# A change to a kernel

A Trainium2 kernel in raw Bass. Each change is traced through the code before it is run; then its result is given, and at the end why.

## The inputs

From the reference program:

~~~python
kernel_name = 'mk_macaron_d2_jaxref_r8_4ea749'
~~~

The reference program's inputs, by name, type and shape:

~~~text
L0_attn_x: float32 [8, 256, 128]
L0_attn_time_decay: float32 [128]
L0_attn_time_first: float32 [128]
L0_attn_W_tm: float32 [128, 384]
L0_attn_g1: float32 [128]
L0_attn_b1: float32 [128]
L0_attn_tmk: float32 [1, 1, 128]
L0_attn_tmv: float32 [1, 1, 128]
L0_attn_tmr: float32 [1, 1, 128]
L0_attn_W_cm: float32 [128, 512]
L0_attn_W_cp: float32 [512, 128]
L0_attn_g2: float32 [128]
L0_attn_b2: float32 [128]
L0_attn_cmk: float32 [1, 1, 128]
L0_attn_cmr: float32 [1, 1, 128]
L0_ffn_w_router: float32 [128, 8]
L0_ffn_fc1_w: float32 [8, 128, 256]
L0_ffn_fc2_w: float32 [8, 128, 128]
L0_ffn_gate_w: float32 [128, 256]
L0_ffn_up_w: float32 [128, 256]
L0_ffn_down_w: float32 [256, 128]
L1_attn_W_in: float32 [256, 128]
L1_attn_W_dt: float32 [16, 128]
L1_attn_b_dt: float32 [16]
L1_attn_W_B: float32 [1024, 128]
L1_attn_W_C: float32 [1024, 128]
L1_attn_W_out: float32 [128, 128]
L1_attn_A_log: float32 [16]
L1_ffn_w12: float32 [8, 256, 128]
L1_ffn_w3: float32 [8, 128, 128]
L1_ffn_shared_w1: float32 [512, 128]
L1_ffn_shared_w2: float32 [512, 128]
L1_ffn_shared_w3: float32 [128, 512]
L1_ffn_router_w: float32 [8, 128]
L1_ffn_expert_bias: float32 [8]
~~~

## The kernel

This version passes the check below. Parts that the changes do not touch are left out, as marked.

~~~python
from contextlib import ExitStack
import concourse.bass as bass
from concourse import mybir
ALU = mybir.AluOpType
ACT = mybir.ActivationFunctionType
AX = mybir.AxisListType
F32 = mybir.dt.float32
F32R = mybir.dt.float32r
BF16 = mybir.dt.bfloat16
U32 = mybir.dt.uint32
P = 128
BATCH, SEQ = 8, 256
# ... lines 13 to 15 left out
BLK = BT * P
# ... lines 17 to 20 left out
class Count:
    def __init__(self, sem):
        self.sem = sem
        self.base = 0
    def at(self, value):
        least = value if isinstance(value, int) else value.min_val
        assert least + self.base > 0
        return value + self.base
# ... lines 29 to 72 left out
def ffn_stream(nc, tag, counts, spare, sb, ps, x, xt, consts, kinds, gate_dram, norm, loads=(), splits=(), out_dram=None, entry=None, begun=0, tail=None, heads=None, opening=None):
# ... lines 74 to 91 left out
    c = counts
# ... lines 93 to 118 left out
    with ExitStack() as ctx:
# ... lines 120 to 383 left out
        def _(dve):
# ... lines 385 to 451 left out
            def add_out(n):
                after(dve, c["ot"], n + 1)
                xb = x[:, bass.ts(n % NBLK, BT)]
                nc.vector.scalar_tensor_tensor(out=xb, in0=ps_o[:].rearrange("p (j c) -> p j c", j=BT), scalar=0.5,
                                               in1=xb, op0=ALU.mult, op1=ALU.add).then_inc(c["out"].sem, 1)
            def body(n):
                U = kind(n).units
                for p in range(U):
# ... lines 460 to 464 left out
                    if p == 0 and n:
                        add_out(n - 1)
# ... lines 467 to 553 left out
            if tail:
                tail.add_out(dve, -1, BATCH - 1, last_bank)
# ... lines 556 to 558 left out
            add_out(BLOCKS - 1)
        @block.gpsimd
        def _(pool):
# ... lines 562 to 615 left out
            if opening:
                G.memset(consts["ident"][:], 0.0).then_inc(c["filled"].sem, 1)
                G.memset(consts["minus_half"][:], -0.5).then_inc(c["filled"].sem, 1)
                G.iota(rank[:], [[0, BT], [1, EXPERTS]], base=0, channel_multiplier=0,
                       allow_small_or_imprecise_dtypes=True).then_inc(c["filled"].sem, 1)
                pool.wait_ge(c["filled"].sem, c["filled"].at(3))
                G.affine_select(out=consts["ident"][:], in_=consts["ident"][:], compare_op=ALU.not_equal, fill=1.0, base=0,
# ... lines 623 to 678 left out
    for n in range(BLOCKS):
        for name in per:
            c[name].base += 1
        for name in ("a", "b", "sil", "p1", "hhi", "hlo", "down"):
            c[name].base += kind(n).units
        for name in ("gap", "g12") if kind(n).softmax else ("score",):
            c[name].base += 1
        for k in range(ROWS):
            c[f"row{k}"].base += 32
        c["stored"].base += 16
        c["prod"].base += EXPERTS
    if heads:
        for name in ("xn", "xt", "xhi", "xlo", "stats", "moments", "veps", "rstd"):
            c[name].base += 3
    if out_dram is not None:
        c["io"].base += 16 * NBLK
    if opening:
        c["filled"].base += 4
    c["raw_hi"].base += len(splits)
    c["raw_lo"].base += len(splits)
# ... lines 699 to 751 left out
def rwkv_phase(nc, counts, spare, sb, ps, x, xt, consts, w, v, entry, norm):
# ... lines 753 to 756 left out
    c = counts
    with ExitStack() as ctx:
# ... lines 759 to 770 left out
        kx, sq = tiles("kx", [P, BLK]), tiles("sq", [P, BLK])
# ... lines 772 to 790 left out
        def _(pe):
# ... lines 792 to 814 left out
            def turn_x2(m):
                h = m % 2
                pe.wait_ge(c["r_x2"].sem, c["r_x2"].at(m + 1))
                pe.wait_ge(c["r_g"].sem, c["r_g"].at(m + 1))
                for j in range(BT):
                    b, s = j // 2, j % 2
                    last = pe.transpose(key_bank(m)[:, bass.ts(j, P)], x2[h][:, b, 1 + s * P:1 + (s + 1) * P], ident[:])
                last.then_inc(c["r_t2"].sem, 1)
            def turn_z2(m):
                h = m % 2
                pe.wait_ge(c["r_tok2"].sem, c["r_tok2"].at(m + 1))
                pe.wait_ge(c["r_y"].sem, c["r_y"].at(m + 1))
                for j in range(BT):
                    last = pe.transpose(val_bank(m)[:, bass.ts(j, P)], ytok[m][:, j], ident[:])
                last.then_inc(c["r_t3"].sem, 1)
            def grow(n):
                m, j = n // GROWN, n % GROWN
                pe.wait_ge(c["r_zf2"].sem, c["r_zf2"].at(m + 1))
                if n >= 2:
                    pe.wait_ge(c["r_kx"].sem, c["r_kx"].at(n - 1))
                pe.matmul(kk_bank(n)[:], w["cm"][:, j], zf2[m % 2][:], start=True, stop=True).then_inc(c["r_kk"].sem, 1)
            def shrink(n):
                m, j = n // GROWN, n % GROWN
                pe.wait_ge(c["r_sq"].sem, c["r_sq"].at(n + 1))
                if j == 0 and m:
                    pe.wait_ge(c["r_out"].sem, c["r_out"].at(m))
                pe.matmul(grown[2][:], w["cp"][:, j], sq[n % 2][:], start=j == 0, stop=j == GROWN - 1).then_inc(c["r_vv"].sem, 1)
# ... lines 842 to 851 left out
                pe.wait_ge(c["xn"].sem, c["xn"].at(m + 1))
                pe.wait_ge(c["r_tr"].sem, c["r_tr"].at(NBLK))
                for j in range(BT):
                    last = pe.transpose(mixed[4][:, bass.ts(j, P)], norm["xn"][:, j], ident[:])
                last.then_inc(c["xt"].sem, 1)
            def idle(signal, m, count):
                pe.wait_ge(c[signal].sem, c[signal].at(m + 1))
                for j in range(count):
                    pe.transpose(grown[2][:, bass.ts(j % BT, P)], ident[:], ident[:])
            turn_in(1)
            mix_rec(0)
            mix_key(1)
            mix_val(0)
            mix_rec(1)
            mix_val(1)
            idle("r_th", 0, 12)
            idle("r_aa", 0, 12)
            idle("r_q2", 0, 12)
            turn_x2(0)
            idle("r_st2", 0, 14)
            idle("r_aa", 1, 14)
            turn_z2(0)
            turn_x2(1)
            turn_in(2)
            grow(0)
            grow(1)
            mix_key(2)
            grow(2)
            shrink(0)
            shrink(1)
            turn_z2(1)
            grow(3)
            mix_rec(2)
            turn_in(3)
            grow(4)
            shrink(2)
            mix_key(3)
            shrink(3)
            grow(5)
            mix_val(2)
            mix_val(3)
# ... lines 893 to 913 stand in the diff
            grow(12)
            grow(13)
            turn_out(2)
            grow(14)
            grow(15)
            shrink(12)
            shrink(13)
            shrink(14)
            shrink(15)
            head_turn(0)
            turn_out(3)
        @block.scalar
        def _(act):
            A = nc.scalar.activation
            def tokens(m, which):
                act.wait_ge(c["r_rs"].sem, c["r_rs"].at(m + 1))
                if m >= 2:
                    act.wait_ge(c["r_tt"].sem, c["r_tt"].at(m - 1))
                last = apply_norm(nc, x, entry, m, which)
                if which:
                    last.then_inc(c["r_tok"].sem, 1)
            def take_y(m):
                h = m % 2
                act.wait_ge(c["r_tt"].sem, c["r_tt"].at(m + 1))
                if m >= 2:
                    act.wait_ge(c["r_x2"].sem, c["r_x2"].at(m - 1))
                take_turned(nc, y0[h], key_bank(m)).then_inc(c["r_y0"].sem, 1)
            def take_z(m):
                h = m % 2
                act.wait_ge(c["r_tt"].sem, c["r_tt"].at(m + 1))
                if m >= 2:
                    act.wait_ge(c["r_x2"].sem, c["r_x2"].at(m - 1))
                A(zf[h][:], val_bank(m)[:], ACT.Identity, bias=v["b1"], scale=v["g1"]).then_inc(c["r_zf"].sem, 1)
            def decays(m):
                h = m % 2
                act.wait_ge(c["r_low"].sem, c["r_low"].at(m + 1))
                A(t1[h][:], t1[h][:], ACT.Exp)
                A(t2[h][:], t2[h][:], ACT.Exp, scale=-1.0).then_inc(c["r_d"].sem, 1)
            def logs(m):
                h = m % 2
                act.wait_ge(c["r_S"].sem, c["r_S"].at(m + 1))
                A(sums[h][:, 1:1 + BLK], sums[h][:, 1:1 + BLK], ACT.Ln).then_inc(c["r_ln"].sem, 1)
            def factors(m):
                h = m % 2
                act.wait_ge(c["r_low2"].sem, c["r_low2"].at(m + 1))
                A(t1[h][:], t1[h][:], ACT.Exp)
                A(t2[h][:], t2[h][:], ACT.Exp, scale=-1.0).then_inc(c["r_e"].sem, 1)
            def thresh(m):
                h = m % 2
                act.wait_ge(c["r_g2"].sem, c["r_g2"].at(m + 1))
                if m >= 2:
                    act.wait_ge(c["r_q2"].sem, c["r_q2"].at(m - 1))
                A(th[h][:], gam[h][:], ACT.Tanh, bias=v["nuwh"], scale=0.5).then_inc(c["r_th"].sem, 1)
            def receive(m):
                h = m % 2
                act.wait_ge(c["r_r"].sem, c["r_r"].at(m + 1))
                if m >= 2:
                    act.wait_ge(c["r_p"].sem, c["r_p"].at(m - 1))
                A(gate_of(m), mixed[4][:], ACT.Tanh, scale=0.5).then_inc(c["r_tr"].sem, 1)
            def shifted_k(m):
                h = m % 2
                act.wait_ge(c["r_wrap"].sem, c["r_wrap"].at(m + 1))
                if m >= 2:
                    act.wait_ge(c["r_kx"].sem, c["r_kx"].at(GROWN * (m - 1)))
                A(seqs(xpk[h][:]), prev(x2[h]), ACT.Copy, scale=v["omck"]).then_inc(c["r_xk"].sem, 1)
            def shifted_r(m):
                h = m % 2
                act.wait_ge(c["r_wrap"].sem, c["r_wrap"].at(m + 1))
                if m >= 2:
                    act.wait_ge(c["r_gate"].sem, c["r_gate"].at(m - 1))
                A(seqs(xpr[h][:]), prev(x2[h]), ACT.Copy, scale=v["omcr"]).then_inc(c["r_xr"].sem, 1)
            def tokens2(m):
                h = m % 2
                act.wait_ge(c["r_rs2"].sem, c["r_rs2"].at(m + 1))
                if m >= 2:
                    act.wait_ge(c["r_t3"].sem, c["r_t3"].at(m - 1))
                for j in range(BT):
                    last = A(ytok[m][:, j], key_bank(m)[:, bass.ts(j, P)], ACT.Identity, bias=rs[h][:, 3, j:j + 1],
                             scale=rs[h][:, 1, j:j + 1])
                last.then_inc(c["r_tok2"].sem, 1)
            def take_z2(m):
                h = m % 2
                act.wait_ge(c["r_t3"].sem, c["r_t3"].at(m + 1))
                if m >= 2:
                    act.wait_ge(c["r_kk"].sem, c["r_kk"].at(GROWN * (m - 1)))
                    act.wait_ge(c["r_rr"].sem, c["r_rr"].at(m - 1))
                A(zf2[h][:], val_bank(m)[:], ACT.Identity, bias=v["b2"], scale=v["g2"]).then_inc(c["r_zf2"].sem, 1)
            def receive2(m):
# ... lines 1002 to 1007 stand in the diff
            act.wait_ge(c["r_vec"].sem, c["r_vec"].at(1))
            take_y(1)
            take_z(1)
            decays(0)
            receive(0)
            logs(0)
            decays(1)
            factors(0)
            thresh(0)
            logs(1)
            receive(1)
            tokens(2, 0)
            thresh(1)
            factors(1)
            tokens(2, 1)
            tokens(3, 0)
            tokens2(0)
            shifted_k(0)
            take_z2(0)
            take_z(2)
            take_y(2)
            shifted_r(0)
            shifted_r(1)
            shifted_k(1)
            tokens2(1)
            decays(2)
            tokens(3, 1)
            take_z2(1)
            receive(2)
            receive2(0)
            take_z(3)
            take_y(3)
            logs(2)
            receive2(1)
            thresh(2)
            factors(2)
            decays(3)
# ... lines 1045 to 1061 stand in the diff
            V = nc.vector
            def measure(m):
                take_stats(nc, x, entry, m).then_inc(c["r_st"].sem, 1)
                dve.wait_ge(c["r_st"].sem, c["r_st"].at(m + 1))
                take_moments(nc, entry, m).then_inc(c["r_mom"].sem, 1)
            def running_max(m):
                h = m % 2
                dve.wait_ge(c["r_k"].sem, c["r_k"].at(m + 1))
                for b in range(NS):
                    last = V.tensor_tensor_scan(mx[h][:, b, 1:T1], v["w"].broadcast_to([P, SEQ]),
                                                seqs(key_bank(m)[:])[:, b], LOW, ALU.add, ALU.max)
                last.then_inc(c["r_M"].sem, 1)
            def lead(m):
                h = m % 2
                dve.wait_ge(c["r_M"].sem, c["r_M"].at(m + 1))
                if m >= 2:
                    dve.wait_ge(c["r_th"].sem, c["r_th"].at(m - 1))
                V.scalar_tensor_tensor(out=seqs(gam[h][:]), in0=prev(mx[h]), scalar=v["w"], in1=seqs(key_bank(m)[:]),
                                       op0=ALU.add, op1=ALU.subtract).then_inc(c["r_g"].sem, 1)
            def parts(m):
                h = m % 2
                dve.wait_ge(c["r_g"].sem, c["r_g"].at(m + 1))
                V.tensor_scalar(t1[h][:], gam[h][:], 0.0, None, ALU.min)
                V.tensor_scalar(t2[h][:], gam[h][:], 0.0, None, ALU.max).then_inc(c["r_low"].sem, 1)
            def total(m):
                h = m % 2
                dve.wait_ge(c["r_d"].sem, c["r_d"].at(m + 1))
                V.tensor_tensor_scan(sums[h][:, 1:1 + BLK], t1[h][:], t2[h][:], 0.0, ALU.mult, ALU.add).then_inc(c["r_S"].sem, 1)
            def lead2(m):
                h = m % 2
                dve.wait_ge(c["r_ln"].sem, c["r_ln"].at(m + 1))
                V.tensor_tensor(gam[h][:], gam[h][:], sums[h][:, 0:BLK], ALU.add).then_inc(c["r_g2"].sem, 1)
            def parts2(m):
                h = m % 2
                dve.wait_ge(c["r_g2"].sem, c["r_g2"].at(m + 1))
                V.tensor_scalar(t1[h][:], gam[h][:], 0.0, None, ALU.min)
                V.tensor_scalar(t2[h][:], gam[h][:], 0.0, None, ALU.max).then_inc(c["r_low2"].sem, 1)
            def numerator(m):
                h = m % 2
                dve.wait_ge(c["r_e"].sem, c["r_e"].at(m + 1))
                dve.wait_ge(c["r_v"].sem, c["r_v"].at(m + 1))
                V.tensor_tensor(t2[h][:], t2[h][:], val_bank(m)[:], ALU.mult).then_inc(c["r_ev"].sem, 1)
            def numerators(m):
                h = m % 2
                dve.wait_ge(c["r_ev"].sem, c["r_ev"].at(m + 1))
                V.tensor_tensor_scan(aa[h][:, 1:1 + BLK], t1[h][:], t2[h][:], 0.0, ALU.mult, ALU.add).then_inc(c["r_aa"].sem, 1)
            def apart(m):
                h = m % 2
                dve.wait_ge(c["r_aa"].sem, c["r_aa"].at(m + 1))
                V.tensor_tensor(t1[h][:], aa[h][:, 0:BLK], val_bank(m)[:], ALU.subtract).then_inc(c["r_q"].sem, 1)
            def blend(m):
                h = m % 2
                dve.wait_ge(c["r_q"].sem, c["r_q"].at(m + 1))
                dve.wait_ge(c["r_th"].sem, c["r_th"].at(m + 1))
                V.scalar_tensor_tensor(out=t1[h][:], in0=th[h][:], scalar=1.0, in1=t1[h][:], op0=ALU.add,
                                       op1=ALU.mult).then_inc(c["r_q2"].sem, 1)
# ... lines 1118 to 1120 left out
                V.scalar_tensor_tensor(out=t2[h][:], in0=t1[h][:], scalar=0.5, in1=val_bank(m)[:], op0=ALU.mult,
                                       op1=ALU.add).then_inc(c["r_y"].sem, 1)
            def received(m):
                h = m % 2
                dve.wait_ge(c["r_y"].sem, c["r_y"].at(m + 1))
                dve.wait_ge(c["r_tr"].sem, c["r_tr"].at(m + 1))
                V.scalar_tensor_tensor(out=t1[h][:], in0=gate_of(m), scalar=1.0, in1=t2[h][:], op0=ALU.add,
                                       op1=ALU.mult).then_inc(c["r_p"].sem, 1)
            def residual(m):
                h = m % 2
                dve.wait_ge(c["r_p"].sem, c["r_p"].at(m + 1))
                if m >= 2:
                    dve.wait_ge(c["r_ot"].sem, c["r_ot"].at(m - 1))
                V.scalar_tensor_tensor(out=mid(x2[h]), in0=seqs(t1[h][:]), scalar=0.5, in1=mid(y0[h]), op0=ALU.mult,
                                       op1=ALU.add).then_inc(c["r_x2"].sem, 1)
            def wrap(m):
                h = m % 2
                dve.wait_ge(c["r_x2"].sem, c["r_x2"].at(m + 1))
                V.tensor_copy(x2[h][:, :, 0:1], x2[h][:, :, SEQ:T1]).then_inc(c["r_wrap"].sem, 1)
            def measure2(m):
                h = m % 2
                dve.wait_ge(c["r_t2"].sem, c["r_t2"].at(m + 1))
                for j in range(BT):
                    last = V.bn_stats(stats[h][:, j], key_bank(m)[:, bass.ts(j, P)])
                last.then_inc(c["r_st2"].sem, 1)
                dve.wait_ge(c["r_st2"].sem, c["r_st2"].at(m + 1))
                for j in range(BT):
                    last = V.bn_aggr(mom[h][:, j], stats[h][:, j])
                last.then_inc(c["r_mom2"].sem, 1)
            def gate_in(m):
                h = m % 2
                dve.wait_ge(c["r_zf2"].sem, c["r_zf2"].at(m + 1))
                dve.wait_ge(c["r_xr"].sem, c["r_xr"].at(m + 1))
                V.scalar_tensor_tensor(out=xpr[h][:], in0=zf2[h][:], scalar=v["cmr"], in1=xpr[h][:], op0=ALU.mult,
                                       op1=ALU.add).then_inc(c["r_rr"].sem, 1)
            def shift(n):
                dve.wait_ge(c["r_kk"].sem, c["r_kk"].at(n + 1))
                dve.wait_ge(c["r_xk"].sem, c["r_xk"].at(n // GROWN + 1))
                if n >= 2:
                    dve.wait_ge(c["r_sq"].sem, c["r_sq"].at(n - 1))
                V.scalar_tensor_tensor(out=kx[n % 2][:], in0=kk_bank(n)[:], scalar=v["cmk"], in1=xpk[n // GROWN % 2][:],
# ... lines 1162 to 1167 stand in the diff
                                       op1=ALU.mult).then_inc(c["r_sq"].sem, 1)
            def gated(m):
                h = m % 2
                dve.wait_ge(c["r_vv"].sem, c["r_vv"].at(GROWN * (m + 1)))
                dve.wait_ge(c["r_tr2"].sem, c["r_tr2"].at(m + 1))
                if m >= 2:
                    dve.wait_ge(c["r_ot"].sem, c["r_ot"].at(m - 1))
                V.scalar_tensor_tensor(out=tg[h][:], in0=xpr[h][:], scalar=1.0, in1=grown[2][:], op0=ALU.add,
                                       op1=ALU.mult).then_inc(c["r_gate"].sem, 1)
            def add_out(m):
                dve.wait_ge(c["r_ot"].sem, c["r_ot"].at(m + 1))
                xb = x[:, bass.ts(m, BT)]
                V.tensor_tensor(xb, grown[2][:].rearrange("p (j c) -> p j c", j=BT), xb, ALU.add).then_inc(c["r_out"].sem, 1)
            def head_measure(m):
                if m:
                    dve.wait_ge(c["xn"].sem, c["xn"].at(m))
                dve.wait_ge(c["r_out"].sem, c["r_out"].at(m + 1))
                for j in range(BT):
                    last = V.bn_stats(norm["stats"][:, j], x[:, m * BT + j])
                last.then_inc(c["stats"].sem, 1)
                dve.wait_ge(c["stats"].sem, c["stats"].at(m + 1))
                for j in range(BT):
                    last = V.bn_aggr(norm["moments"][:, j], norm["stats"][:, j])
                last.then_inc(c["moments"].sem, 1)
            def head_normal(m):
                dve.wait_ge(c["rstd"].sem, c["rstd"].at(m + 1))
                for j in range(BT):
                    last = V.scalar_tensor_tensor(out=norm["xn"][:, j], in0=x[:, m * BT + j], scalar=norm["moments"][:, j, 0:1],
                                                  in1=norm["rstd"][:, j:j + 1].broadcast_to([P, P]), op0=ALU.subtract,
                                                  op1=ALU.mult)
                last.then_inc(c["xn"].sem, 1)
            def head_low(m):
                dve.wait_ge(c["xhi"].sem, c["xhi"].at(m + 1))
                some = bass.ts(m, BLK)
                V.tensor_tensor(xt[1][:, some], mixed[4][:], xt[0][:, some].bitcast(F32), ALU.subtract).then_inc(c["xlo"].sem, 1)
            dve.wait_ge(c["r_vec"].sem, c["r_vec"].at(1))
            for h in range(2):
                V.memset(mx[h][:, :, 0:1], LOW)
                V.memset(sums[h][:, 0:1], 0.0)
                V.memset(aa[h][:, 0:1], 0.0)
            running_max(0)
# ... lines 1209 to 1215 left out
            lead2(0)
            parts2(0)
            total(1)
            numerator(0)
            numerators(0)
            apart(0)
            blend(0)
            output(0)
            received(0)
            lead2(1)
            residual(0)
            parts2(1)
            measure2(0)
            numerator(1)
            numerators(1)
            apart(1)
            blend(1)
            wrap(0)
            output(1)
            received(1)
            residual(1)
            wrap(1)
            measure2(1)
            shift(0)
            shift(1)
            square(0)
            square(1)
            running_max(2)
            lead(2)
            parts(2)
            shift(2)
            gate_in(0)
            total(2)
            gate_in(1)
            shift(3)
            square(2)
            square(3)
            shift(4)
            square(4)
            lead2(2)
            running_max(3)
            parts2(2)
            lead(3)
            parts(3)
            numerator(2)
            numerators(2)
            total(3)
            gated(0)
# ... lines 1264 to 1297 stand in the diff
            shift(11)
            square(11)
            head_measure(0)
# ... lines 1301 to 1313 stand in the diff
            head_measure(1)
            head_low(0)
            add_out(3)
        @block.gpsimd
        def _(pool):
            G = nc.gpsimd
            half = consts["minus_half"]
            def scale(m):
                scale_norms(nc, pool, c, consts, entry, m)
            def scale2(m):
                r, mean, var = rs[m % 2], mom[m % 2][:, :, 0], mom[m % 2][:, :, 1]
                pool.wait_ge(c["r_mom2"].sem, c["r_mom2"].at(m + 1))
                G.tensor_scalar(r[:, 0], var, LN_EPS, None, ALU.add)
                G.tensor_scalar(r[:, 2], mean, -1.0, None, ALU.mult).then_inc(c["r_c3"].sem, 1)
                pool.wait_ge(c["r_c3"].sem, c["r_c3"].at(2 * m + 1))
                G.tensor_tensor(r[:, 1], r[:, 0], half[:, 0:BT], ALU.pow).then_inc(c["r_c3"].sem, 1)
                pool.wait_ge(c["r_c3"].sem, c["r_c3"].at(2 * m + 2))
                G.tensor_tensor(r[:, 3], r[:, 1], r[:, 2], ALU.mult).then_inc(c["r_rs2"].sem, 1)
            def head_scale(m):
                pool.wait_ge(c["moments"].sem, c["moments"].at(m + 1))
                G.tensor_scalar(norm["veps"][:], norm["moments"][:, :, 1], LN_EPS, None, ALU.add).then_inc(c["veps"].sem, 1)
                pool.wait_ge(c["veps"].sem, c["veps"].at(m + 1))
                G.tensor_tensor(norm["rstd"][:], norm["veps"][:], half[:, 0:BT], ALU.pow).then_inc(c["rstd"].sem, 1)
            scale(3)
            scale2(0)
            scale2(1)
            scale2(2)
            scale2(3)
# ... lines 1342 to 1347 stand in the diff
            c[name].base += once[name]
        else:
            c[name].base += per.get(name, 1) * NBLK
# ... lines 1351 to 1356 stand in the diff
              "m_out m_sl").split()
SPENT = (RWKV_SEMS + [None] * len(MAMBA_SEMS))[:len(MAMBA_SEMS)]
class MambaHead:
    def __init__(self, sb, nc, counts, w_dt, vec, u, xt, ident):
        self.nc, self.c, self.w_dt, self.vec, self.u, self.xt, self.ident = nc, counts, w_dt, vec, u, xt, ident
        self.exp_a = sb("mb_expa", [P, HEADS], F32)
        self.na = sb("mb_na", [P, TILES, HEADS], F32)
        self.grid = sb("mb_grid", [P, TILES, HEADS], F32)
        self.cut = sb("mb_cut", [P, 2, TILES * HEADS], F32)
        self.cut_p = [sb("mb_cut" + p, [P, 2, TILES * HEADS], F32R) for p in ("hi", "lo")]
        self.gt_f, self.le_f, self.later = (sb("mb_" + n, [P, P], F32) for n in ("gt_f", "le_f", "later"))
        self.gt, self.le = (sb("mb_" + n, [P, P], F32R) for n in ("gt", "le"))
        self.odd, self.even, self.minus_odd, self.minus_low = (sb("mb_" + n, [P, 1], F32)
                                                               for n in ("odd", "even", "minus_odd", "minus_low"))
        self.own = sb("mb_own", [P, 4], F32)
    def steps(self, pe, a, b, bank):
        for t in range(a, b):
            last = three_pass(pe, bank[:, t], [q[:, bass.ts(t, P)] for q in self.xt], self.w_dt, True, True)
        last.then_inc(self.c["m_pu"].sem, 1)
    def biased(self, a, b, steps):
        return self.nc.vector.tensor_tensor(self.u[:, a:b], steps, self.vec["b_dt"][:].unsqueeze(1).broadcast_to(
            [P, b - a, HEADS]), ALU.add)
    def minus_size(self, a, b):
        some = self.u[:, a:b]
        return self.nc.vector.scalar_tensor_tensor(out=self.na[:, a:b], in0=some, scalar=-1.0, in1=some, op0=ALU.mult,
                                                   op1=ALU.min)
    def softplus(self, act, part, a, b):
        c, A, some = self.c, self.nc.scalar.activation, self.na[:, a:b]
        act.wait_ge(c["m_na"].sem, c["m_na"].at(part + 1))
        if part == 0:
            A(self.exp_a[:], self.vec["a_log"][:], ACT.Exp)
        A(some, some, ACT.Exp).then_inc(c["m_ex"].sem, 1)
        act.wait_ge(c["m_ex"].sem, c["m_ex"].at(part + 1))
        A(some, some, ACT.Ln, bias=1.0).then_inc(c["m_ln"].sem, 1)
    def step_sizes(self, dve, part, a, b):
        c, V, u, na = self.c, self.nc.vector, self.u[:, a:b], self.na[:, a:b]
        dve.wait_ge(c["m_ln"].sem, c["m_ln"].at(part + 1))
        V.scalar_tensor_tensor(out=u, in0=u, scalar=0.0, in1=na, op0=ALU.max, op1=ALU.add).then_inc(c["m_dt"].sem, 1)
        dve.wait_ge(c["m_dt"].sem, c["m_dt"].at(part + 1))
        V.scalar_tensor_tensor(out=na, in0=u, scalar=-1.0, in1=self.exp_a[:].unsqueeze(1).broadcast_to([P, b - a, HEADS]),
                               op0=ALU.mult, op1=ALU.mult).then_inc(c["m_dA"].sem, 1)
# ... lines 1398 to 1402 left out
        cut, cut_hi, cut_lo = (t[:, :, a * HEADS:b * HEADS] for t in (self.cut, *self.cut_p))
# ... lines 1404 to 1414 left out
    def triangles(self, pool):
# ... lines 1416 to 1419 left out
        G.affine_select(out=self.gt_f[:], in_=self.gt_f[:], compare_op=ALU.is_gt, fill=0.0, base=0,
                        pattern=[[-1, P]], channel_multiplier=1)
        G.affine_select(out=self.le_f[:], in_=self.le_f[:], compare_op=ALU.is_ge, fill=0.0, base=0,
# ... lines 1423 to 1438 left out
class MambaTail:
    def __init__(self, sb, nc, counts, x, zs, w_out, ident):
        self.nc, self.c, self.x, self.zs, self.w_out, self.ident = nc, counts, x, zs, w_out, ident
# ... lines 1442 to 1488 left out
    def add_out(self, dve, m, seq, bank):
        c = self.c
        dve.wait_ge(c["m_ow"].sem, c["m_ow"].at(m + 1))
        xb = self.x[:, bass.ts(seq, 2)]
        self.nc.vector.tensor_tensor(xb, bank[:, 2:4], xb, ALU.add).then_inc(c["m_out"].sem, 1)
def mamba_phase(nc, counts, spare, sb, ps, x, xt, consts, w, keep, spent, norm, head, tail):
    c = counts
    credit = {"m_out": 1, "m_cap": 2, "m_yc": 1, "m_sl": 1}
    for name, k in credit.items():
        c[name].base += k
    GROUPS = HEADS // 4
    PIECES = (0, 2, 1, 3)
    with ExitStack() as ctx:
# ... lines 1502 to 1518 left out
        cut, cut_p = head.cut, head.cut_p
# ... lines 1520 to 1702 left out
        def _(act):
            A = nc.scalar.activation
# ... lines 1705 to 1710 left out
            def bend(m):
                act.wait_ge(c["m_sl"].sem, c["m_sl"].at(m))
                A(bent, zs[:, bass.ds(m * 2, 2)], ACT.Tanh).then_inc(c["m_th"].sem, 1)
# ... lines 1714 to 1716 left out
            def section(h, m, first=False, more=True, head=None, group=None):
                for q in range(GROUPS):
                    for t in range(2):
                        g = m * 8 + (2 * q + t)
                        act.wait_ge(c["m_cap"].sem, c["m_cap"].at(g + 1))
                        A(sm[q % 2][t][:], sm[q % 2][t][:], ACT.Exp).then_inc(c["m_E"].sem, 1)
# ... lines 1723 to 1746 left out
            def take_in(k):
# ... lines 1748 to 1750 left out
                A(zs[:, tiles2], ps_in[k % 2][:, :, P:2 * P], ACT.Copy, scale=0.5).then_inc(c["m_zs"].sem, 1)
# ... lines 1752 to 1758 left out
            def take_ends(part, a, b):
                act.wait_ge(c["m_sum"].sem, c["m_sum"].at(part + 1))
                A(ee[:, :, a:b], ps_sum[part][:, :, a:b], ACT.Exp).then_inc(c["m_ee"].sem, 1)
# ... lines 1762 to 1790 left out
        def _(dve):
# ... lines 1792 to 1861 left out
            def section(h, m, first=False, more=True, measured=None, head=None, group=None):
# ... lines 1863 to 1892 left out
                if not first:
                    tail.add_out(dve, m - 1, m - 1, ps_y)
# ... lines 1895 to 2002 left out
            pool.wait_ge(c["filled"].sem, c["filled"].at(4))
            section(0, 0, first=True)
            pool.wait_ge(c["m_grid"].sem, c["m_grid"].at(8))
            pool.wait_ge(c["m_ee"].sem, c["m_ee"].at(3))
            section(1, 1)
            section(0, 2)
            pool.wait_ge(c["m_grid"].sem, c["m_grid"].at(10))
            with pool.Fori(0, 2) as i:
                section(1, i * 2 + 3, measured=i)
                section(0, i * 2 + 4)
            section(1, BATCH - 1, more=False)
        @block.sync
        def _(sp):
            for name, k in credit.items():
                sp.sem_inc(c[name].sem, k)
    for name, k in {"m_mask": 1, "m_grid": 10, "m_cut": 2, "m_rest": 2, "m_wide": 2, "m_pu": 1, "m_first": 1, "m_C": 4, "m_H": 4, "m_T": 4,
                    "m_st": 1, "m_mom": 1, "m_c": 1, "m_rs": 1, "m_tok": 1, "m_t": 1, "m_xh": 1, "m_xl": 1, "m_pj": 8, "m_zs": 8,
                    "m_u": 7, "m_na": 2, "m_ex": 2, "m_ln": 2, "m_dt": 2, "m_dA": 2, "m_dh": 2, "m_dl": 2, "m_sum": 2, "m_ee": 3,
                    "filled": 4}.items():
        c[name].base += k
    for name, k in {"m_bc": 4, "m_bh": 4, "m_mv": 1, "m_D": 8, "m_E": 8, "m_cap": 8, "m_CB": 8, "m_off": 4, "m_read": 8,
                    "m_xp": 1, "m_xd": 1, "m_Y": 4, "m_yc": 1, "m_sel": 1, "m_yo": 1, "m_yb": 1, "m_yt": 1, "m_yT": 1,
                    "m_yh": 1, "m_yl": 1, "m_ow": 1, "m_out": 1, "m_th": 1, "m_sl": 1}.items():
        c[name].base += k * BATCH
def program(nc, a, out):
    with ExitStack() as ctx:
        def sb(name, shape, dt):
            return ctx.enter_context(nc.sbuf_tensor(name, shape, dt))
        def sem(name):
            return ctx.enter_context(nc.semaphore(name))
        x = sb("x", [P, TILES, P], F32)
        xt = [sb(f"xt_{s}", [P, TOKENS], F32R) for s in ("hi", "lo")]
        consts = {
            "ident": sb("ident", [P, P], F32),
            "iota8": sb("iota8", [P, BT, EXPERTS], F32),
            "minus_half": sb("minus_half", [P, TILES], F32),
        }
        bias = sb("bias", [P, EXPERTS], F32)
        norm = {"stats": sb("norm_stats", [P, BT, 6], F32), "moments": sb("norm_moments", [P, BT, 2], F32),
                "veps": sb("norm_veps", [P, BT], F32), "rstd": sb("norm_rstd", [P, BT], F32),
                "xn": sb("norm_xn", [P, BT, P], F32)}
        names = ("a b sil p1 hhi hlo prod row0 row1 row2 row3 store stored down route xn xt xhi xlo lg lgs lgt gth gates gt gts acc_s ot out "
# ... lines 2045 to 2050 stand in the diff
        gate_dram = nc.dram_tensor("gate_rows", (NBLK * EXPERTS * BT, P), F32, kind="Internal").ap()
        x_dram = a["L0_attn_x"].rearrange("b (h p) c -> p (b h) c", p=P)
        out_dram = out.rearrange("b (h p) c -> p (b h) c", p=P)
        def ffn_jobs(w, gate, up, down, e_up, e_down, router):
            S = w.shared
            jobs = [((S, 2, P), [(lambda r: r[:, :, 0], gate), (lambda r: r[:, :, 1], up)]) + tuple(t[:, 0:S] for t in w.up),
                    ((S, P), [(lambda r: r, down)]) + tuple(t[:, 0:S] for t in w.down)]
            for h in range(2):
                s = slice(S + 4 * h, S + 4 * h + 4)
                jobs.append(((4, 2, P), [(lambda r: r.rearrange("p e a c -> p e (a c)"), e_up[:, 4 * h:4 * h + 4])])
                            + tuple(t[:, s] for t in w.up))
            jobs.append(((EXPERTS, P), [(lambda r: r, e_down)]) + tuple(t[:, S:S + EXPERTS] for t in w.down))
            jobs.insert(2, ((EXPERTS,), [(lambda r: r, router)]) + tuple(t[:] for t in w.router))
            return jobs
        def ps(name, shape, dt):
            return nc.psum_tensor(name, shape, dt)
        def scoped(name, shape, dt):
            return nc.sbuf_tensor(name, shape, dt)
        def owned(scope):
            return lambda name, shape, dt: scope.enter_context(nc.sbuf_tensor(name, shape, dt))
        def whole(r):
            return r
        w1_jobs = ffn_jobs(
            w1, a["L1_ffn_shared_w1"].rearrange("d (s i) -> d s i", i=P), a["L1_ffn_shared_w2"].rearrange("d (s i) -> d s i", i=P),
            a["L1_ffn_shared_w3"].rearrange("(s i) c -> i s c", i=P), a["L1_ffn_w12"].rearrange("e d r -> d e r"),
            a["L1_ffn_w3"].rearrange("e r d -> r e d"), a["L1_ffn_router_w"])
        kept = {"xraw": sb("mb_xraw", [P, TILES, P], F32)}
        mb_vec = {"b_dt": sb("mb_bdt", [P, HEADS], F32), "a_log": sb("mb_alog", [P, HEADS], F32)}
        stage_a = kept["xraw"][:].rearrange("p t c -> p (t c)")
        stage_b = sb("mb_stage", [P, 3 * P + HEADS], F32)
        mb_raws = [stage_b[:, 0:2 * P], stage_b[:, 3 * P:3 * P + HEADS], stage_b[:, 2 * P:3 * P],
                   stage_a[:, 0:8 * P], stage_a[:, 8 * P:16 * P]]
        row = [P, HEADS]
        mb_sources = [a["L1_attn_W_in"], a["L1_attn_W_dt"], a["L1_attn_W_out"], a["L1_attn_W_B"], a["L1_attn_W_C"]]
        mb = RawWeights(None, counts, "mb", [(None, [(whole, source)], None, None) for source in mb_sources], [
            (mb_vec["b_dt"][:], a["L1_attn_b_dt"].rearrange("(q e) -> q e", q=1).broadcast_to(row)),
            (mb_vec["a_log"][:], a["L1_attn_A_log"].rearrange("(q e) -> q e", q=1).broadcast_to(row))], raws=mb_raws)
        layer0 = ctx.enter_context(ExitStack())
        w0 = FfnWeights(owned(layer0), "w0", 2)
        w0_jobs = ffn_jobs(
            w0, a["L0_ffn_gate_w"].rearrange("d (s i) -> d s i", i=P), a["L0_ffn_up_w"].rearrange("d (s i) -> d s i", i=P),
# ... lines 2092 to 2122 left out
        rw_set = RawWeights(None, counts, "rw", [
# ... lines 2124 to 2128 left out
        w1_set = RawWeights(owned(raw_scope), counts, "w1", w1_jobs, one_semaphore=False)
# ... lines 2130 to 2132 left out
        w0_set = RawWeights(None, counts, "w0", [w0_jobs[k] for k in (0, 2, 3, 1, 4, 5)], one_semaphore=False, raws=places)
        w1_set.arrived = [(count, total + used) for (count, total), (_, used) in zip(w1_set.arrived, w0_set.arrived)]
        def mamba_head():
            kept["u"] = stage_b[:, 0:TILES * HEADS].rearrange("p (t h) -> p t h", h=HEADS)
            return MambaHead(owned(ctx), nc, counts, mb_w["dt"], mb_vec, kept["u"], xt, consts["ident"])
        def mamba_stage(head):
            keep = owned(ctx)
            kept.update(zs=keep("mb_zs", [P, TILES, P], F32))
            tail = MambaTail(keep, nc, counts, x, kept["zs"], mb_w["out"], consts["ident"])
            mamba_phase(nc, counts, spare, scoped, ps, x, xt, consts, mb_w, kept, w0.down, norm, head, tail)
# ... lines 2143 to 2148 left out
        for k, stage in enumerate(STAGES):
# ... lines 2150 to 2153 left out
            if stage[:3] == "ffn" and (k == 0 or STAGES[k - 1][:3] != "ffn"):
# ... lines 2155 to 2159 left out
                ffn_stream(nc, f"p{k}", counts, spare, scoped, ps, x, xt, consts, [ffn_kind(n) for n in stages], gate_dram, norm,
# ... lines 2161 to 2165 left out
            if stage == "rwkv":
                rwkv_phase(nc, counts, spare, scoped, ps, x, xt, consts, rw, v, entry, norm)
                rwkv_scope.close()
        if STAGES[-1][:3] != "ffn":
            with nc.Block() as block:
                @block.sync
                def _(sp):
                    sp.dma_start(out_dram, x[:]).then_inc(counts["io"].sem, 16)
                    sp.wait_ge(counts["io"].sem, counts["io"].at(16))
# ... lines 2175 to 2200 left out
~~~

## The check

Each version is built for the chip and then run in the instruction-level simulator with its race detector on. The run must end, and the outputs must be finite and agree with the reference within bounds. A version can fail by a data race, a semaphore race, a deadlock, NaN or inf, wrong values, a read of memory that it has not written, or a refusal by the build. The simulator fills memory that was never written with NaN and refuses most reads of bytes that still belong to an earlier tile.

## Change 1, to the kernel above

~~~diff
--- before.py
+++ after.py
@@ -893,21 +893,21 @@
             mix_rec(3)
             turn_out(0)
             grow(6)
+            turn_x2(2)
+            shrink(4)
             grow(7)
-            shrink(4)
-            turn_x2(2)
             shrink(5)
             shrink(6)
+            turn_z2(2)
             shrink(7)
-            turn_z2(2)
+            grow(8)
+            grow(9)
             turn_out(1)
-            grow(8)
+            shrink(8)
             turn_x2(3)
-            grow(9)
+            shrink(9)
             grow(10)
-            shrink(8)
             grow(11)
-            shrink(9)
             turn_z2(3)
             shrink(10)
             shrink(11)
@@ -1002,6 +1002,13 @@
                 h = m % 2
                 act.wait_ge(c["r_rr"].sem, c["r_rr"].at(m + 1))
                 A(xpr[h][:], xpr[h][:], ACT.Tanh, scale=0.5).then_inc(c["r_tr2"].sem, 1)
+            def square(n):
+                act.wait_ge(c["r_kx"].sem, c["r_kx"].at(n + 1))
+                act.wait_ge(c["r_sq"].sem, c["r_sq"].at(n))
+                act.wait_ge(c["r_vv"].sem, c["r_vv"].at(n - 1))
+                A(kx[n % 2][:], kx[n % 2][:], ACT.Relu).then_inc(c["r_rect"].sem, 1)
+                act.wait_ge(c["r_rect"].sem, c["r_rect"].at(RECT.index(n) + 1))
+                A(sq[n % 2][:], kx[n % 2][:], ACT.Square).then_inc(c["r_sq"].sem, 1)
             def head_high(m):
                 act.wait_ge(c["xt"].sem, c["xt"].at(m + 1))
                 nc.scalar.copy(xt[0][:, bass.ts(m, BLK)], mixed[4][:]).then_inc(c["xhi"].sem, 1)
@@ -1045,17 +1052,21 @@
             logs(3)
             receive(3)
             thresh(3)
+            factors(3)
             shifted_k(2)
             shifted_r(2)
-            factors(3)
             tokens2(2)
             take_z2(2)
+            square(8)
+            square(9)
             tokens2(3)
             shifted_k(3)
             take_z2(3)
             shifted_r(3)
             receive2(2)
             receive2(3)
+            square(12)
+            square(14)
             head_high(0)
         @block.vector
         def _(dve):
@@ -1162,6 +1173,8 @@
                                        op0=ALU.mult, op1=ALU.add).then_inc(c["r_kx"].sem, 1)
             def square(n):
                 dve.wait_ge(c["r_kx"].sem, c["r_kx"].at(n + 1))
+                if n - 1 in RECT:
+                    dve.wait_ge(c["r_sq"].sem, c["r_sq"].at(n))
                 if n >= 2:
                     dve.wait_ge(c["r_vv"].sem, c["r_vv"].at(n - 1))
                 V.scalar_tensor_tensor(out=sq[n % 2][:], in0=kx[n % 2][:], scalar=0.0, in1=kx[n % 2][:], op0=ALU.max,
@@ -1264,34 +1277,32 @@
             apart(2)
             blend(2)
             output(2)
+            received(2)
+            residual(2)
+            add_out(0)
+            lead2(3)
+            parts2(3)
+            measure2(2)
+            wrap(2)
             shift(5)
             square(5)
             shift(6)
-            received(2)
-            add_out(0)
-            residual(2)
-            lead2(3)
-            wrap(2)
-            parts2(3)
-            measure2(2)
+            numerator(3)
+            numerators(3)
             square(6)
             shift(7)
+            apart(3)
             square(7)
-            numerator(3)
-            numerators(3)
+            blend(3)
+            shift(8)
             gated(1)
-            apart(3)
-            blend(3)
             output(3)
             received(3)
             residual(3)
-            shift(8)
-            square(8)
+            shift(9)
             measure2(3)
             add_out(1)
-            shift(9)
             shift(10)
-            square(9)
             gate_in(2)
             square(10)
             wrap(3)
@@ -1301,13 +1312,11 @@
             gate_in(3)
             gated(2)
             shift(12)
-            square(12)
             shift(13)
             square(13)
             add_out(2)
             shift(14)
             shift(15)
-            square(14)
             square(15)
             head_normal(0)
             gated(3)
@@ -1342,6 +1351,7 @@
             head_scale(0)
             head_scale(1)
     per = {"r_kk": 4, "r_kx": 4, "r_sq": 4, "r_vv": 4, "r_c1": 2, "r_c3": 2}
+    c["r_rect"].base += len(RECT)
     once = {"r_prep": 1, "r_om": 1, "r_uw": 1, "r_vec": 1}
     for name in RWKV_SEMS:
         if name in once:
@@ -1351,6 +1361,7 @@
 RWKV_SEMS = ("r_st r_mom r_rs r_tok r_tt r_y0 r_zf r_k r_v r_r r_M r_g r_low r_d r_S r_ln r_g2 r_low2 r_e r_th r_tr r_ev r_aa "
              "r_q r_q2 r_y r_p r_x2 r_wrap r_t2 r_st2 r_mom2 r_rs2 r_tok2 r_t3 r_zf2 r_xk r_xr r_rr r_tr2 r_kk r_kx r_sq r_vv r_gate "
              "r_ot r_out r_prep r_om r_uw r_vec r_c1 r_c3").split()
+RECT = (8, 9, 12, 14)
 HEADS, STATE, HEAD_DIM = 16, 64, 8
 MAMBA_SEMS = ("m_pu m_first m_th m_st m_mom m_c m_rs m_tok m_t m_xh m_xl m_pj m_u m_na m_ex m_ln m_dt m_dA m_dh m_dl m_zs m_sum m_ee "
               "m_bc m_bh m_mask m_grid m_cut m_rest m_wide m_C m_H m_T m_mv m_D m_cap m_E m_CB m_off m_read m_xp m_xd m_Y m_yc m_sel m_yo m_yb m_yt m_yT m_yh m_yl m_ow "
@@ -2045,6 +2056,7 @@
                  "stats moments veps rstd score gap key top hot share g12 filled io raw0 raw1 raw2 raw3 raw4 raw5 raw_hi raw_lo x0 x1 x2 rw_raw w1_raw mb_raw").split()
         counts = {n: Count(sem("s_" + n)) for n in names}
         counts.update({n: Count(sem(n)) for n in RWKV_SEMS})
+        counts["r_rect"] = Count(sem("r_rect"))
         counts.update({n: counts[spent] if spent else Count(sem(n)) for n, spent in zip(MAMBA_SEMS, SPENT)})
         spare = {n: sem("spare_" + n) for n in ("pe", "act", "dve", "pool")}
         w1 = FfnWeights(sb, "w1", 4)
~~~

### Trace

1. The diff, in order:
- PE: reorders `turn_x2(2)`, `shrink(4)`, `turn_z2(2)`, `grow(8)`, `grow(9)`, `shrink(8)`, `turn_x2(3)`, `shrink(9)`. Touches key, value, kk banks and `grown[2]`.
- ACT: new `square(n)`: Relu in place on `kx[n % 2]`, then Square into `sq[n % 2]`, using `r_kx`, `r_sq`, `r_vv`, `r_rect`.
- ACT list: `factors(3)` moves earlier; `square(8)`, `(9)`, `(12)`, `(14)` added.
- DVE `square`: extra `r_sq` wait when `n - 1 in RECT`.
- DVE list: reorders the block 2 and 3 work; squares 8, 9, 12, 14 removed.
- `r_rect` base grows by 4; `RECT = (8, 9, 12, 14)`; one semaphore added.

2. Do two engines now race on `r_sq`? ACT `square(8)` waits `r_sq.at(8)`, so all DVE squares up to 7 are done. ACT `square(9)` waits 9. DVE `square(10)` has 9 in RECT and waits 10; DVE 11 follows it. ACT 12 waits 12, DVE 13 waits 13, ACT 14 waits 14, DVE 15 waits 15. Every increment has one possible owner.

3. Are the buffers guarded? For n = 8, ACT waits `r_kx` 9 (`shift(8)` wrote `kx[0]`) and `r_vv` 7 (`shrink(6)` has read `sq[0]`). Relu increments `r_rect`; Square waits for `RECT.index(8) + 1` = 1. `shift(10)` overwrites `kx[0]` only after `r_sq` 9. For n = 14, the indices are 4 in `r_rect`, 15 in `r_kx`, 13 in `r_vv`. The same-engine read-after-write has its semaphore, and both functions take SBUF operands. max(k,0) squared is the former formula.

4. Constants: `per` gives `r_kk` and `r_vv` 4 per block, so GROWN is 4. `shrink(4)` has m = 1, j = 0; `shrink(8)` has m = 2, j = 0; `shrink(12)` has m = 3, j = 0. Each of these runs `pe.wait_ge(c["r_out"].sem, c["r_out"].at(m))`.

5. Queues around block 1's end. Does `shrink(4)` get its `r_out` 1? DVE runs `residual(2)`, then `add_out(0)`, needing `r_ot` 1. PE's `turn_out(0)` stands before `shrink(4)`, and the body is left out, but `r_gate` 1 from `gated(0)` already stands. `measure2(2)` comes after `add_out(0)`, and its `turn_x2(2)` is before `shrink(4)`. This place proceeds.

6. Middle: `lead2(3)` feeds `thresh(3)`; `parts2(3)` feeds `factors(3)`; `numerator(3)` gets `r_e` 4. `wrap(2)` feeds `shifted_k(2)`, `measure2(2)` feeds Pool `scale2(2)`, then `tokens2(2)`, `turn_z2(2)`, `take_z2(2)`. `square(6)` needs `r_vv` 5 from `shrink(4)`; `square(7)` needs 6 from `shrink(5)`. `shrink(7)` gets `r_sq` 8, then `grow(8)` feeds `shift(8)` and ACT `square(8)`. `gated(1)` has `r_vv` 8. All of this advances.

7. Next on PE: `grow(9)`, `turn_out(1)`, `shrink(8)`, `turn_x2(3)`. `shrink(8)` waits `r_sq` 9, which ACT gives, and `r_out.at(2)`, which needs `add_out(0)` and `add_out(1)`. Where is `add_out(1)`? DVE runs `residual(3)`, `shift(9)`, `measure2(3)`, `add_out(1)`.

8. `measure2(3)` opens with `dve.wait_ge(c["r_t2"].sem, c["r_t2"].at(m + 1))`, so `r_t2` 4. Only `turn_x2` is printed as incrementing `r_t2`, once per m; the fourth is `turn_x2(3)`, now behind `shrink(8)` on PE. Thus PE waits for `add_out(1)`, DVE waits at `measure2(3)` for `turn_x2(3)`, and each lies behind the other's blocked wait. Before the change, `turn_x2(3)` preceded `shrink(8)`, so no cycle existed.

9. Could a base credit open it? `at` adds one base to every wait in the phase, and bases rise by `NBLK` after it, so 4 means the fourth `turn_x2`. The Trainium skill's page on the TensorEngine states that MATMULs stay in program order and only LDWEIGHTS is pulled ahead; a semaphore wait blocks the PE stream, so `turn_x2(3)` cannot pass it.

10. Remaining places: `shrink(12)` waits `r_out` 3, and `add_out(2)` follows `square(13)`, whose `r_vv` 12 comes from `shrink(11)` and whose `r_sq` 13 comes from ACT `square(12)`. That needs `receive2(3)` from `gate_in(3)`, placed earlier. No second cycle appears there.

11. The new ACT squares are well ordered, but the PE/DVE cycle through `shrink(8)` and `measure2(3)` is met on every schedule. The forecast is a hang in block 2 of the rwkv phase, before any output is stored.

Verdict before the run: it deadlocks (chance of passing: 3 in 100).

### Result

The version deadlocked.

~~~text
DeadlockException: Deadlock detected!
simulate(): machine quiescent with 26 timeline(s) still parked — deadlock:
  core 0 I-2039: parked on SemWait { wait: SyncWait { sync_type: semaphore, id: 202, ant_name: Some("r_out"), wait_mode: sem_ge_imm, wait_value: Some(2), wait_reg: None }, receive_overhead_ns: 29 }
  core 0 I-2262: parked on SemWait { wait: SyncWait { sync_type: semaphore, id: 188, ant_name: Some("r_rs2"), wait_mode: sem_ge_imm, wait_value: Some(4), wait_reg: None }, receive_overhead_ns: 4 }
  core 0 I-2556: parked on SemWait { wait: SyncWait { sync_type: semaphore, id: 185, ant_name: Some("r_t2"), wait_mode: sem_ge_imm, wait_value: Some(4), wait_reg: None }, receive_overhead_ns: 7 }
[cut]
~~~

## Trying a fix

Step 8 found it: I-2039 is `shrink(8)` at `r_out` 2, I-2556 `measure2(3)` at `r_t2` 4; I-2262, `tokens2(3)` at `r_rs2` 4, starves behind them. The list is cut. Putting `turn_x2(3)` first restores its old precedence; moving `add_out(1)` would also do.

~~~diff
--- before.py
+++ after.py
@@ -904,6 +904,6 @@
             grow(9)
             turn_out(1)
+            turn_x2(3)
             shrink(8)
-            turn_x2(3)
             shrink(9)
             grow(10)
~~~

`turn_x2(3)` needs `r_x2` 4 and `r_g` 4. `residual(3)` gives the first once `turn_out(1)` has raised `r_ot` to 2, and neither needs `shrink(8)`. Then `measure2(3)` and `add_out(1)` run and `r_out` reaches 2. No count or buffer changes. The later ACT squares meet their waits in order, with `square(12)` before DVE `square(13)`. The risk left is a race in the change's other reorderings, which the deadlock hid. Chance of passing: 88 in 100.

The patched version passed the check.

The run confirms that the order of `turn_x2(3)` and `shrink(8)` was the fault, and no race hidden by it showed; the patched version was not run on a chip. This is a cure: every wait stays. It gives up running `shrink(8)` ahead of `turn_x2(3)`, which waits for `residual(3)`. Moving `add_out(1)` is untested. That `turn_out(1)` raises `r_ot` is likely, as its body is left out.

## Why change 1 failed

Two in-order queues hang when each is blocked at a wait whose increment is queued behind the other's blocked wait. The rule comes from the code's waits and queue order. Before the change `add_out(1)` already followed `measure2(3)`; PE's order, `turn_x2(3)` ahead of `shrink(8)`, was the protection. A chip would hang as well (not run): the Trainium skill's page on debugging hangs lists unsatisfiable semaphore waits as a cause.

The trace in hindsight. The forecast was right. Step 8 decided it, and step 7 supplied the other half. Step 5 relies on `turn_out(0)`, whose body is left out, as the step itself notes; the cycle also assumes that no left-out line raises `r_out` or `r_t2`, and both runs fit that. The failing run bears out step 9 on the base credit, since the waits print as bare 2 and 4. It could not settle steps 2, 3 and 10 on the new ACT squares and the later `shrink(12)`; the patched version keeps those lines and passed, which supports these steps in the simulator.

To carry over. When a change reorders calls on an in-order engine queue, take each wait on the moved calls and on the calls whose order against them changed, find the call that raises it, and check whether that call stands behind a wait on another engine that needs, directly or through further queues, something queued later on the first. Reordering one queue alone can close such a cycle.
